# A change to a kernel

A Trainium2 kernel in raw Bass. Each change is traced through the code before it is run; then its result is given, and at the end why.

## The inputs

From the reference program:

~~~python
kernel_name = 'mk_metaformer_d2_conv_nchw128_r4_e8d652'
~~~

The reference program's inputs, by name, type and shape:

~~~text
x: float32 [8, 32, 64, 64]
L0_conv_w1_real: float32 [32, 32, 32, 32]
L0_conv_w1_imag: float32 [32, 32, 32, 32]
L0_conv_w2_real: float32 [32, 32, 32, 32]
L0_conv_w2_imag: float32 [32, 32, 32, 32]
L0_ffn_gate_w: float32 [16, 32]
L0_ffn_gate_b: float32 [16]
L0_ffn_weight1: float32 [16, 33, 128]
L0_ffn_weight2: float32 [16, 129, 32]
L1_conv_w_d: float32 [32, 32, 9]
L1_conv_b_d: float32 [32]
L1_conv_w_u: float32 [32, 32, 9]
L1_conv_b_u: float32 [32]
L1_conv_w_r: float32 [32, 32, 9]
L1_conv_b_r: float32 [32]
L1_conv_w_l: float32 [32, 32, 9]
L1_conv_b_l: float32 [32]
L1_ffn_gate_w: float32 [16, 32]
L1_ffn_gate_b: float32 [16]
L1_ffn_weight1: float32 [16, 33, 128]
L1_ffn_weight2: float32 [16, 129, 32]
~~~

## The kernel

This version passes the check below. Parts that the changes do not touch are left out, as marked.

~~~python
from contextlib import ExitStack
import numpy as np
import concourse.bass as bass
from concourse import mybir
B, C, H, W = 8, 32, 64, 64
P = 128
BL, BH = P // C, B * C // P
TOK = H * W
KY = W // 2
NE, NHID = 16, 128
Q = 4
HO = H // Q
TAPS = 9
NT = TOK // P
BANK = 512
NW = 4
WRUN = W // NW
MO = P // 2
CHAINS = ((0, 4), (4, 8))
OC = P // 2
SEEDS = ((0, 1), (1, 2))
KYC = 4
NCH = KY // KYC
X8 = H // 2 // Q
WCOLS = 2 * X8 * KYC * 2 * C
NF = BH * TOK
LN_C_EPS, LN_T_EPS = (1e-6, 1e-6), 1e-5
MASKED = -3.0e38
F32 = mybir.dt.float32
BF16 = mybir.dt.bfloat16
ALU = mybir.AluOpType
ACT = mybir.ActivationFunctionType
AX_X = mybir.AxisListType.X
def build_kernel(nc, x_in, dft, wspec, conv_w, conv_b, gate_w, gate_b, w1, w2, b2, own, out):
    with ExitStack() as ctx:
        def sb(name, shape, dt=F32):
            return ctx.enter_context(nc.sbuf_tensor(name, shape, dt))
        def sem(name):
            return ctx.enter_context(nc.semaphore(name))
        RA, RB, RCD = sb("RA", [P, NF]), sb("RB", [P, NF]), sb("RCD", [P, 2 * NF])
        RC, RD = RCD[:, 0:NF], RCD[:, NF:2 * NF]
        RE = sb("RE", [P, 3 * WCOLS])
        PS = ctx.enter_context(nc.psum_tensor("PS", [P, 8, BANK], F32))
# ... lines 44 to 47 left out
        convb_sb = sb("convb_sb", [P, 4])
        gate_sb = sb("gate_sb", [P, 2, BL * NE])
        proj = sb("proj", [P, 2, P + BL * NE])
        gateb_sb = sb("gateb_sb", [P, 2])
        w1_sb = sb("w1_sb", [C + 1, NE, NHID])
        w2_sb, b2_sb = sb("w2_sb", [P, 2, NE, C]), sb("b2_sb", [C, 2, NE])
        eps_sb = sb("eps_sb", [P, 2])
        sums, std, rstd = sb("sums", [P, 256]), sb("std", [P, 256]), sb("rstd", [P, 256])
        cand, top8 = sb("cand", [P, 4 * 8]), sb("top8", [P, 8])
        negmax, expsum, rsum = sb("negmax", [P, 1]), sb("expsum", [P, 1]), sb("rsum", [P, 1])
        ones = sb("ones", [1, C])
        rs_row, rs_rep = sb("rs_row", [1, P]), sb("rs_rep", [C, P])
        pooled = sb("pooled", [C + 1, B, NE])
        hid = sb("hid", [P, NE, B])
        eout = sb("eout", [C, B, NE])
        espread = sb("espread", [P, B, C])
        warm = sb("warm", [P, P], BF16)
        s_x = [sem(f"x_loaded{i}") for i in range(8)]
        s_dft, s_par = sem("dft_loaded"), sem("params_loaded")
        s_w1 = [sem(f"w1_loaded{i}") for i in range(2)]
        s_wc = [sem(f"wspec_loaded{i}") for i in range(3)]
        s_xr = sem("x_reloaded")
        s_set, s_zero = sem("memsets_done"), sem("xb_zeroed")
        s_gp, s_gpc = sem("gate_projected"), sem("gate_copied")
        s_cen, s_sq, s_sum = sem("ln_centred"), sem("squared"), sem("summed")
        s_xc, s_sqp = sem("centred_copied"), sem("squared_pool")
        s_std, s_rec, s_nrm = sem("std_ready"), sem("rstd_ready"), sem("ln_normed")
        s_full, s_da, s_dd = sem("group_full"), sem("group_drained_act"), sem("group_drained_dve")
        s_f2, s_xba, s_xbd = sem("spectrum_full"), sem("xb_written_act"), sem("xb_written_dve")
        s_mix, s_ma, s_md = sem("mixed"), sem("mix_drained_act"), sem("mix_drained_dve")
        s_t0, s_t1 = sem("products_re_turned"), sem("products_im_turned")
        s_tmp, s_comb = sem("products_im_copied"), sem("products_combined")
        s_tf, s_td = sem("turned_full"), sem("turned_drained")
        s_df, s_dr = sem("dft_h_full"), sem("dft_h_drained")
        s_if1, s_res = sem("image_full"), sem("residual_added")
        s_pr, s_lg = sem("projected"), sem("logits_scaled")
        s_ld, s_pm = sem("logits_drained"), sem("top8_of_quarter")
        s_mx, s_nm, s_rep = sem("top8_found"), sem("negmax_ready"), sem("top8_replaced")
        s_exp, s_rs, s_msk = sem("exps_ready"), sem("rsum_ready"), sem("weights_masked")
        s_ord = sem("weights_ordered")
        s_wt, s_wtd = sem("weights_turned"), sem("weights_scaled")
        s_rt, s_rr = sem("rsum_turned"), sem("rsum_row_copied")
        s_rb, s_rp = sem("rsum_spread"), sem("rsum_rep_copied")
        s_pl, s_pc = sem("pooled_full"), sem("pooled_copied")
        s_h, s_g = sem("hidden_full"), sem("gelu_done")
        s_o, s_ob = sem("experts_full"), sem("experts_biased")
        s_ot, s_os = sem("experts_turned"), sem("experts_spread")
        s_sc, s_ad = sem("scatter_full"), sem("scatter_added")
        s_ff, s_fd = sem("follower_full"), sem("follower_drained")
        s_st, s_cv = sem("state_ready"), sem("conv_ready")
        s_seed, s_arc, s_pad = sem("bias_in_bank"), sem("row_archived"), sem("state_zeroed")
        s_bits, s_arl = sem("banks_written"), sem("last_rows_archived")
        s_ph = [sem(f"columns_in{j}") for j in range(Q)]
        s_php = [sem(f"columns_in_pool{j}") for j in range(Q)]
        s_co = [sem(f"conv_out{i}") for i in range(NW)]
        s_cop = sem("conv_out_pool")
        s_x3, s_x3d, s_out = sem("conv_added_pool"), sem("conv_added_dve"), sem("stored")
        N_SET, N_PAR = 5, 7
        def blk(region, n):
            return region[:, n * P:(n + 1) * P]
        def banks(b0, nb):
            return PS[:, b0:b0 + nb, :].rearrange("p k c -> p (k c)")
        XB = RB[:, :].rearrange("p (s x z r q b) -> p s x z r q b", s=2, x=X8, z=2 * KYC, r=2, q=Q)
        Z = RCD[:, :].rearrange("p (c x w n) -> p c x w n", c=NCH, x=X8, w=2)
        V = RA[:, :].rearrange("p (c x a r n) -> p c x a r n", c=NCH, x=X8, a=2, r=2)
        V_of_b = RA[:, :].rearrange("p (c m b) -> p c m b", c=NCH, b=B)
        WR = RE[:, :].rearrange("p (s a x y n) -> p s a x y n", s=3, a=2, x=X8, y=KYC)
        imtmp = RE[:, 0:2 * 1024].rearrange("p (s n) -> p s n", s=2)
        square = RE[:, 2 * WCOLS:3 * WCOLS].rearrange("p (s n) -> p s n", s=2)
        LT = RD[:, 0:TOK].rearrange("p (t h n) -> p t h n", h=BH, t=NT)
        L = (RB[:, 0:TOK], RC[:, 0:TOK])
        L2, E = RD[:, 0:TOK], RD[:, TOK:2 * TOK]
        WTOK = RE[:, 0:WCOLS].rearrange("p (t n) -> p t n", t=NT)
        XW = RD.rearrange("p (i b o v) -> p i b o v", i=Q, b=B, o=HO)
        XV = RE[:, 0:NF].rearrange("p (j b o v) -> p j b o v", j=Q, b=B, o=HO)
        XF = RB[:, :].rearrange("p (v j b o) -> p (v j) b o", v=HO, j=Q, b=B)
        CO = RD.rearrange("p (k i w t o) -> p k i w t o", k=NW, i=Q, w=WRUN, t=BH)
        X3 = RA[:, :].rearrange("p (k t i w o) -> p k t i w o", k=NW, t=BH, i=Q, w=WRUN)
        state = RE[:, 2 * WCOLS + 3072:2 * WCOLS + 3072 + 4 * B * (HO + 2)].rearrange(
            "p (s b v) -> p s b v", s=4, b=B)
        def by_run(ap, k):
            return ap.rearrange("p (o i w) -> p i w o", o=HO, i=Q)[:, :, W - WRUN * (k + 1):W - WRUN * k, :]
        G_T1 = 0
        G_LT = (8, 12)
        LN0, EX0 = (0, 16), (8, 24)
        POOL_GROUPS = (1, 3, 5)
        LNS, EXS = (0, 13), (8, 21)
        def slot(j):
            return banks(2 * (j % 4), 2)
        def wait_drained(eng, j):
            eng.wait_ge(s_da, j // 2 + 1)
            if j >= 1:
                eng.wait_ge(s_dd, (j + 1) // 2)
        def wait_one_drained(eng, j):
            eng.wait_ge(s_dd if j % 2 else s_da, j // 2 + 1)
        def turn_slot(g):
            return banks(2 * (g % 2), 2)
        def dft_slot(g):
            return banks(4 + 2 * (g % 2), 2)
        def f1_pairs(g, i):
            o = RC.rearrange("p (t k r h) -> p t h r k", t=BH, k=KY, r=2)[:, g // 4, 16 * (g % 4):16 * (g % 4) + 16]
            return [(o, i.rearrange("p (h r k) -> p h r k", r=2, k=KY))]
        def t1_pairs(j):
            g = j - G_T1
            return [(RA[:, 1024 * g:1024 * g + 1024], slot(j))]
        def xb_pairs(c, first):
            pairs = []
            for bl in (first, first + 1):
                for q in range(Q):
                    i = PS[C * bl:C * bl + C, 2 * (c % 2):2 * (c % 2) + 2, :].rearrange(
                        "p h (z q r x) -> p q h z r x", q=Q, r=2, x=X8)
                    o = XB[C * q:C * q + C, c % 2, :, :, :, q].rearrange("p x z r (h b) -> p b h z r x", h=BH)
                    pairs.append((o[:, bl], i[:, q]))
            return pairs
        def z_bank(c, k):
            return RCD[:, 2048 * c + BANK * k:2048 * c + BANK * (k + 1)]
        def t2_pairs(c):
            pairs = []
            for bh in range(BH):
                o = RB[:, :].rearrange("p (t k b o) -> p t b k o", t=BH, k=KY, b=BL)[:, bh, :, KYC * c:KYC * c + KYC]
                i = turn_slot(c)[:, BANK * bh:BANK * (bh + 1)].rearrange("p (b y o) -> p b y o", b=BL, y=KYC)
                pairs.append((o, i))
            return pairs
        def if2_pairs(g):
            o = RD.rearrange("p (t h r k) -> p t k r h", t=BH, h=H, r=2)[:, g % 2, 8 * (g // 2):8 * (g // 2) + 8]
            return [(o, dft_slot(g).rearrange("p (k r h) -> p k r h", k=8, r=2))]
        def t3_pairs(g):
            return [(RB[:, 1024 * g:1024 * g + 1024], turn_slot(g))]
        def xw_pairs(g, i):
            i = i.rearrange("p (b o i v) -> p i b o v", b=BL, o=4, i=Q)
            return [(XW[:, k, :, 4 * (g % 4):4 * (g % 4) + 4, :].rearrange("p (b t) o v -> p t b o v", t=BH)[:, g // 4],
                     i[:, k]) for k in range(Q)]
        FED = (5, 9)
        def ln_slot(g):
            return banks(2 * (g % 4), 2)
        def lt_pair(l, j):
            g = j - G_LT[l]
            if l == 0:
                return L[0][:, 1024 * g:1024 * g + 1024], slot(j)
            return by_run(L[1], g), slot(j).rearrange("p (i w o) -> p i w o", i=Q, w=WRUN)
        def part(x, l, g):
            if l == 0:
                return x[:, 1024 * g:1024 * g + 1024]
            return x.rearrange("p (h w) -> p h w", w=W)[:, :, W - WRUN * (g + 1):W - WRUN * g]
        CW = (E, RC[:, TOK:2 * TOK])
        def centred(l, g):
            return RB[:, 1024 * (7 - g):1024 * (8 - g)] if l else RA[:, 1024 * g:1024 * g + 1024]
        def row_count(s, t):
            return 127 * (s // 2) + 63 * (s % 2) + t + 1
        def state_count(s, t, c):
            return len(CHAINS) * (row_count(s, t) - 1) + c + 1
        def seed_of(c):
            return next(i for i, (c0, c1) in enumerate(SEEDS) if c0 <= c < c1)
        def state_slot(s, u):
            return (u + 3 * (s % 2)) % 4
        def conv_bank(s, u, c):
            b0, b1 = CHAINS[c]
            c0, c1 = SEEDS[seed_of(c)]
            bank = 2 * c0 + (s + u + 1) % 2 * (c1 - c0) + c - c0
            return PS[:, bank, 0:(b1 - b0) * HO].rearrange("p (b v) -> p b v", v=HO)
        def archive_row(eng, s, q, u):
            eng.wait_ge(s_st, state_count(s, Q * q + u, len(CHAINS) - 1))
            return row_at(DST[s], s, q, u), state[:, state_slot(s, u), :, 1:1 + HO]
        def row_at(image, s, q, u):
            if s % 2:
                q, u = HO - 1 - q, Q - 1 - u
            if image is XF:
                return XF[:, Q * q + u]
            if image is XW:
                return XW[:, u, :, q, :]
            return XV[:, u, :, :, q]
        SRC, DST = (XW, XW, XV, XF), (XW, XW, XF, XF)
        MOVED = (5, 5, 4, 2)
        def on_pool(n, m):
            return m == 3 or (m == 2 and n % 2 == 0)
        def wait_columns(eng, j):
            share = sum(on_pool(j, i) for i in range(Q))
            eng.wait_ge(s_ph[j], 16 * (Q * len(MOVED) - share))
            eng.wait_ge(s_php[j], 16 * share)
        def move_rows(eng, n, mine, sems):
            o1 = HO - sum(MOVED[:n])
            o0 = o1 - MOVED[n]
            eng.wait_ge(s_arc, 63 + 63 - Q * o0)
            for j in range(Q):
                for i in range(Q):
                    if mine(j, i):
                        eng.dma_start(XV[C * i:C * i + C, j, :, o0:o1, :],
                                      XW[C * j:C * j + C, i, :, o0:o1, :]).then_inc(sems[j], 16)
        def move_columns(eng, v0, v1, mine, done):
            k = NW - 1 - v0 // (HO // NW)
            w0 = Q * v0 % WRUN
            eng.wait_ge(s_arl, 63 - Q * v0)
            for i in range(Q):
                for bl in range(BL):
                    if mine(i, bl):
                        eng.dma_start(CO[C * bl:C * bl + C, k, i, w0:w0 + Q * (v1 - v0)],
                                      XF[C * i:C * i + C, Q * v0:Q * v1, BH * bl:BH * bl + BH, :]
                                      ).then_inc(done, 16)
        def add_conv(eng, k, bh, done):
            eng.tensor_tensor(X3[:, k, bh], CO[:, k, :, :, bh], by_run(RC[:, TOK * bh:TOK * (bh + 1)], k),
                              ALU.add).then_inc(done, 1)
        block = ctx.enter_context(nc.Block())
        @block.sync
        def _(sp):
            for g in range(8):
                sp.dma_start(RA[:, 1024 * g:1024 * g + 1024], x_in[:, 1024 * g:1024 * g + 1024]).then_inc(s_x[g], 16)
            for c in range(2):
                sp.dma_start(RE[:, WCOLS * c:WCOLS * (c + 1)], wspec[c]).then_inc(s_wc[c], 16)
            for o, i in ((conv_sb, conv_w), (convb_sb, conv_b), (gate_sb, gate_w), (gateb_sb, gate_b),
                         (w2_sb, w2), (b2_sb, b2), (own_sb, own)):
                sp.dma_start(o[:], i).then_inc(s_par, 16)
            sp.dma_start(w1_sb[:], w1[0]).then_inc(s_w1[0], 16)
            for c in range(2, NCH):
                if c == 2:
                    sp.wait_ge(s_sum, 8)
                else:
                    sp.wait_ge(s_mix, 4 * (c - 2))
                sp.dma_start(RE[:, WCOLS * (c % 3):WCOLS * (c % 3 + 1)], wspec[c]).then_inc(s_wc[c % 3], 16)
            sp.wait_ge(s_t0, NCH)
            sp.wait_ge(s_t1, NCH)
            sp.dma_start(RC, x_in).then_inc(s_xr, 16)
            sp.wait_ge(s_h, 1)
            sp.dma_start(w1_sb[:], w1[1]).then_inc(s_w1[1], 16)
            for n in range(len(MOVED)):
                move_rows(sp, n, lambda j, i: n < len(MOVED) - 1 or not on_pool(j, i), s_ph)
            for k in range(3):
                move_columns(sp, 12 - 4 * k, 16 - 4 * k, lambda i, bl: True, s_co[k])
            move_columns(sp, 0, 4, lambda i, bl: not on_pool(i, bl), s_co[3])
            for i in range(2 * NW):
                halves = out.rearrange("p (k t a n) -> p k a t n", k=NW, t=BH, a=2)
                done = RA[:, :].rearrange("p (k t a n) -> p k a t n", k=NW, t=BH, a=2)
                sp.wait_ge(s_ad, 16 + 2 * (i + 1))
                sp.dma_start(halves[:, i // 2, i % 2], done[:, i // 2, i % 2]).then_inc(s_out, 16)
            sp.wait_ge(s_out, 16 * 2 * NW)
        @block.gpsimd
        def _(pool):
            pool.memset(RB[:, :], 0.0).then_inc(s_zero, 1)
            def squares(l):
                for g in POOL_GROUPS:
                    pool.wait_ge(s_xc, 8 * l + g + 1)
                    pool.wait_ge(s_sum, EX0[l] + g - 1)
                    xc = centred(l, g)
                    pool.tensor_tensor(square[:, 1, 0:1024], xc, xc, ALU.mult).then_inc(s_sqp, 1)
            squares(0)
            pool.memset(state, 0.0).then_inc(s_pad, 1)
            def archive(s, q, u):
                o, i = archive_row(pool, s, q, u)
                pool.tensor_copy(o, i).then_inc(s_arc, 1)
            for s in range(3):
                if s == 2:
                    move_rows(pool, len(MOVED) - 1, on_pool, s_php)
                    wait_columns(pool, 0)
                    pool.tensor_copy(XF[:, 0], XV[:, 0, :, :, 0])
                for r in range(1, H):
                    archive(s, r // Q, r % Q)
            for k in range(NW - 2):
                pool.wait_ge(s_co[k], 16 * Q * BL)
                for bh in range(BH):
                    add_conv(pool, k, bh, s_x3)
            move_columns(pool, 0, 4, on_pool, s_cop)
            squares(1)
        @block.tensor
        def _(pe):
            def group(j, ins, rhs):
                for n, lhs in enumerate(ins):
                    if rhs is None:
                        m = pe.transpose(blk(slot(j), n), lhs, ident)
                    else:
                        m = pe.matmul(blk(slot(j), n), lhs, rhs, start=True, stop=True)
                m.then_inc(s_full, 1)
            def centre_group(ln, g):
                if ln == 0:
                    pe.wait_ge(s_x[g], 16)
                else:
                    pe.wait_ge(s_ad, 2 * g + 2 if g < 2 else 16)
                if g >= 4:
                    pe.wait_ge(s_fd, 8 * ln + g - 3)
                for n in range(8):
                    if ln == 0:
                        src = blk(RA, 8 * g + n)
                    else:
                        first = 1024 * g + BANK * (n // Q)
                        src = RC[:, first + n % Q:first + BANK:Q]
                    m = pe.matmul(blk(ln_slot(g), n), src, centre, start=True, stop=True)
                m.then_inc(s_cen, 1)
            def norm_tokens(ln, follow):
                def follower(g):
                    pe.wait_ge(s_nrm, 8 * ln + g + 1)
                    follow(g).then_inc(s_ff, 1)
                if ln == 1:
                    follower(0)
                for g in range(2 * ln, 4):
                    centre_group(ln, g)
                for g in range(ln, 8):
                    follower(g)
                    if 1 <= g < 5:
                        centre_group(ln, g + 3)
            def keep_warm(bank, n):
                for _ in range(n):
                    pe.matmul(PS[:, bank, 0:P], warm[:, :], warm[:, :], start=True, stop=True)
# ... lines 348 to 350 left out
            def dft_w(g):
                for n in range(8):
                    m = pe.matmul(blk(ln_slot(g), n), blk(RD, 8 * g + n), fwd_w, start=True, stop=True)
                return m
# ... lines 355 to 357 left out
            for l in range(2):
                m = pe.matmul(PS[:, 6 + l, 0:BL * NE], centre, gate_sb[:, l, :], start=True, stop=True)
            m.then_inc(s_gp, 1)
            for g in range(8):
# ... lines 362 to 366 left out
            def spectrum(c):
# ... lines 368 to 371 left out
                if c >= 2:
                    pe.wait_ge(s_xbd, c - 1)
                    pe.wait_ge(s_xba, c - 1)
                for bh in range(BH):
                    for y in range(KYC):
                        m = pe.matmul(blk(PS[:, 2 * (c % 2) + bh, :], y), blk(RA, bh * KY + c * KYC + y), fwd_h,
                                      start=True, stop=True)
                m.then_inc(s_f2, 1)
            def mix(c):
# ... lines 381 to 383 left out
                for k in range(4):
                    if c >= 1:
                        pe.wait_ge(s_md if k < 2 else s_ma, 2 * (c - 1) + k % 2 + 1)
                    for n in range(8):
                        x, y = divmod(8 * k + n, KYC)
# ... lines 389 to 401 left out
            for c in range(NCH):
                if c == 0:
                    pe.wait_ge(s_xbd, NCH)
                    pe.wait_ge(s_xba, NCH)
                pe.wait_ge(s_md, 2 * NCH if c else 2)
                pe.wait_ge(s_ma, 2 * NCH if c else 2)
                for w, full, read in ((1, s_t1, s_tmp), (0, s_t0, s_comb)):
                    if c >= 2:
# ... lines 410 to 414 left out
            def turn(g, ins):
                for n, lhs in enumerate(ins):
                    m = pe.transpose(blk(turn_slot(g), n), lhs, ident)
                m.then_inc(s_tf, 1)
            def turn_spectrum(c):
                pe.wait_ge(s_comb, max(c + 1, NCH - 1))
                if c >= 2:
                    pe.wait_ge(s_td, c - 1)
                turn(c, [V_of_b[:, c, :, b] for b in range(B)])
            def dft_h(g):
                pe.wait_ge(s_td, 2 * (g // 2) + 2)
                if g >= 2:
                    pe.wait_ge(s_dr, g - 1)
                for n in range(8):
                    m = pe.matmul(blk(dft_slot(g), n), blk(RB, KY * (g % 2) + 8 * (g // 2) + n), inv_h,
                                  start=True, stop=True)
                m.then_inc(s_df, 1)
# ... lines 432 to 440 left out
            def turn_image(g):
                if g == 0:
                    pe.wait_ge(s_dr, 7)
                if g == 4:
                    pe.wait_ge(s_dr, 8)
                pe.wait_ge(s_td, 8 + max(g - 1, 0))
                turn(g, [blk(RD, 8 * g + n) for n in range(8)])
            def dft_w_back(g):
                pe.wait_ge(s_td, 8 + g + 1)
                if g < 2:
                    pe.wait_ge(s_dr, 7 + g)
                else:
                    pe.wait_ge(s_res, g - 1)
                for n in range(8):
                    m = pe.matmul(blk(dft_slot(g), n), blk(RB, 8 * g + n), inv_w, start=True, stop=True)
                m.then_inc(s_if1, 1)
            turn_image(0)
            turn_image(1)
            for g in range(8):
                dft_w_back(g)
                if g + 2 < 8:
                    turn_image(g + 2)
            def experts(l):
                if l == 0:
                    pe.wait_ge(s_gpc, 2)
                    pe.wait_ge(s_res, 6)
                    keep_warm(0, 16)
                    pe.wait_ge(s_res, 8)
                if l == 1:
                    pe.wait_ge(s_st, state_count(3, H - 1, len(CHAINS) - 1))
                for g in range(8):
                    if l == 1:
                        if g < 4:
                            pe.wait_ge(s_x3, 2 * (g // 2) + 2)
                        else:
                            pe.wait_ge(s_x3d, g - 3)
                    if g >= 2:
                        pe.wait_ge(s_xc, 8 * l + g - 1)
                    for n in range(8):
                        t, bh = 8 * (g // 2) + n, g % 2
                        src = blk(RC, bh * NT + t) if l == 0 else blk(RA, 8 * g + n)
                        m = pe.matmul(PS[:, 4 * (g % 2) + n // 2, 192 * (n % 2):192 * (n % 2) + 192], src,
                                      proj[:, l, :], start=True, stop=True)
                    m.then_inc(s_pr, 1)
                for g in range(4):
                    pe.wait_ge(s_lg, 8 * l + 2 * g + 2)
                    if g % 2 == 0:
                        pe.wait_ge(s_xc, 8 * l + 7 + g // 2)
                    group(G_LT[l] + g, [LT[:, 8 * g + n].rearrange("p h n -> p (h n)") for n in range(8)], None)
                pe.wait_ge(s_ld, 4 * l + 4)
                keep_warm(0, 110)
                pe.wait_ge(s_rs, l + 1)
                pe.transpose(PS[0:1, 6, 0:P], rsum[:, :], ident).then_inc(s_rt, 1)
                def pool_tokens(g):
                    pe.wait_ge(s_wtd, 4 * l + g + 1)
                    for t in range(8 * g, 8 * g + 8):
                        for bh in range(BH):
                            xc = blk(centred(l, 2 * (t // 8) + bh), t % 8)
                            for a in range(2):
                                own_rows = slice(MO * a, MO * (a + 1))
                                own_cols = slice(MO * bh + 2 * NE * a, MO * bh + 2 * NE * (a + 1))
                                m = pe.matmul(PS[own_rows, 4 + bh, own_cols], xc[:, own_rows], WTOK[:, t, own_cols],
                                              start=(t == 0), stop=(t == NT - 1))
                    return m
                for g in range(4):
                    pe.wait_ge(s_ord if l else s_msk, g + 1)
                    if g >= 2:
                        pe.wait_ge(s_wtd, 4 * l + g - 1)
                    for n in range(8):
                        m = pe.transpose(blk(banks(2 * (g % 2), 2), n), blk(CW[l], 8 * g + n), ident)
                    m.then_inc(s_wt, 1)
                    if g < 2:
                        keep_warm(7, 14)
                    if g == 1 + 2 * l:
                        pe.wait_ge(s_rr, l + 1)
                        pe.matmul(PS[0:C, 7, 0:P], ones[:, :], rs_row[:, :], start=True, stop=True).then_inc(s_rb, 1)
                    if g >= 1:
                        pool_tokens(g - 1)
# ... lines 519 to 521 left out
                pe.wait_ge(s_w1[l], 16)
                for e in range(NE):
                    for a in range(2):
                        units = slice(MO * a, MO * (a + 1))
# ... lines 526 to 529 left out
                pe.wait_ge(s_g, l + 1)
                for e in range(NE):
                    m = pe.matmul(PS[0:C, 7, B * e:B * e + B], w2_sb[:, l, e, :], hid[:, e, :], start=True, stop=True)
                m.then_inc(s_o, 1)
# ... lines 534 to 539 left out
                for k in range(16):
                    if k >= 4:
                        pe.wait_ge(s_ad, 16 * l + k - 3)
                    if l == 0:
                        bh, ch = divmod(k, 8)
                    else:
                        ch, bh = divmod(k, 2)
                    rhs = CW[l][:, ch * BANK:(ch + 1) * BANK]
                    pe.matmul(PS[:, 4 + k % 4, :], espread[:, BL * bh:BL * bh + BL, :].rearrange("p b o -> p (b o)"), rhs,
                              start=True, stop=True).then_inc(s_sc, 1)
                    if l == 0 and k in FED:
                        centre_group(1, FED.index(k))
            experts(0)
            def turn_rows(g):
                for n in range(8):
                    bl, hb = divmod(n, 2)
                    m = pe.transpose(blk(ln_slot(g), n), blk(RA, 8 * g + BL * hb + bl), ident)
                return m
            norm_tokens(1, turn_rows)
# ... lines 559 to 564 left out
                def step(q, u):
                    for c, (b0, b1) in enumerate(CHAINS):
                        pe.wait_ge(s_st, state_count(s, Q * q + u - 1, c))
                        if c == SEEDS[seed_of(c)][0]:
                            pe.wait_ge(s_seed, len(SEEDS) * (63 * s + Q * q + u - 1) + seed_of(c) + 1)
                        for d in range(3):
                            prev = state[:, state_slot(s, u - 1), b0:b1, d:d + HO]
                            for o in range(0, P, OC):
                                m = pe.matmul(conv_bank(s, u, c)[o:o + OC], conv_sb[:, s, d, o:o + OC], prev,
                                              start=False, stop=(d == 2), skip_group_check=True)
                        m.then_inc(s_cv, 1)
# ... lines 576 to 579 left out
        def _(act):
            act.dma_start(dft_sb[:], dft).then_inc(s_dft, 16)
            def root(n, first, width, eps):
                act.wait_ge(s_sum, n + 1)
                act.activation(std[:, first:first + width], sums[:, first:first + width], ACT.Sqrt, bias=eps,
                               scale=1.0 / C).then_inc(s_std, 1)
            def norm_tokens(ln, pairs):
                def drain_follower(g):
                    act.wait_ge(s_ff, 8 * ln + g + 1)
                    for o, i in pairs(g, ln_slot(g)):
                        m = act.copy(o, i)
                    m.then_inc(s_fd, 1)
                for g in range(8):
# ... lines 593 to 597 left out
                    if LN0[ln] + g >= 2:
                        act.wait_ge(s_sum, LN0[ln] + g - 1)
                    act.activation(square[:, g % 2, 0:1024], ln_slot(g), ACT.Square).then_inc(s_sq, 1)
                    if ln == 1 and g < 2:
                        root(LN0[1] + g, 32 * g, 32, eps_sb[:, 0:1])
# ... lines 603 to 607 left out
            def drain(j, pairs):
                act.wait_ge(s_full, j + 1)
                for o, i in pairs(j):
                    m = act.copy(o, i)
                m.then_inc(s_da, 1)
# ... lines 613 to 616 left out
            def spread(c):
                act.wait_ge(s_f2, c + 1)
                if c == 0:
                    act.wait_ge(s_zero, 1)
                if c >= 2:
                    act.wait_ge(s_mix, 4 * (c - 1))
                for o, i in xb_pairs(c, 2):
                    m = act.copy(o, i)
                m.then_inc(s_xba, 1)
# ... lines 626 to 643 left out
            def experts(l):
                for g in range(8):
                    act.wait_ge(s_pr, 8 * l + g + 1)
                    xc = PS[:, 4 * (g % 2):4 * (g % 2) + 4, 0:384].rearrange("p k (j n) -> p k j n", j=2)[:, :, :, 0:P]
                    t0, bh = 8 * (g // 2), g % 2
                    raw = PS[:, 4 * (g % 2):4 * (g % 2) + 4, 0:384].rearrange("p k (j n) -> p k j n", j=2)[:, :, :, P:]
                    act.copy(LT[:, t0:t0 + 8, bh, :].rearrange("p (k j) n -> p k j n", j=2), raw)
                    if g not in POOL_GROUPS:
                        act.wait_ge(s_sum, EX0[l] + g - 1)
                        act.activation(square[:, g % 2, 0:1024].rearrange("p (k j n) -> p k j n", k=4, j=2), xc,
                                       ACT.Square).then_inc(s_sq, 1)
                    act.copy(centred(l, g).rearrange("p (k j n) -> p k j n", k=4, j=2), xc).then_inc(s_xc, 1)
                    if g >= 1:
                        root(EX0[l] + g - 1, 32 * (g - 1), 32, eps_sb[:, 1:2])
                root(EX0[l] + 7, 224, 32, eps_sb[:, 1:2])
                for j in range(G_LT[l], G_LT[l] + 4):
                    act.wait_ge(s_full, j + 1)
# ... lines 661 to 664 left out
                if l == 1:
                    for k in range(NW):
                        act.wait_ge(s_msk, 4 + k + 1)
                        act.copy(CW[1][:, 1024 * k:1024 * k + 1024].rearrange("p (i w o) -> p i w o", i=Q, w=WRUN),
                                 by_run(E, k)).then_inc(s_ord, 1)
                        if k == 0:
                            act.wait_ge(s_rt, l + 1)
                            act.copy(rs_row[:, :], PS[0:1, 6, 0:P]).then_inc(s_rr, 1)
                else:
                    act.wait_ge(s_rt, l + 1)
                    act.copy(rs_row[:, :], PS[0:1, 6, 0:P]).then_inc(s_rr, 1)
# ... lines 676 to 682 left out
            def seed(s, u, i):
                c0, c1 = SEEDS[i]
                n = (CHAINS[c0][1] - CHAINS[c0][0]) * HO
                first = 2 * c0 + (s + u + 1) % 2 * (c1 - c0)
                banks_of = PS[:, first:first + c1 - c0, 0:n]
                act.copy(banks_of, convb_sb[:, s:s + 1].unsqueeze(2).to_broadcast([P, c1 - c0, n])).then_inc(s_seed, 1)
            act.wait_ge(s_bits, 1)
            for u in (1, 2):
                for i in range(len(SEEDS)):
                    seed(0, u, i)
            for s in range(4):
                def step(q, u, after):
                    if after < 4:
                        for i, (c0, c1) in enumerate(SEEDS):
                            act.wait_ge(s_st, state_count(s, Q * q + u, c1 - 1))
                            seed(after, u if after == s else u - 1, i)
                    if s == 3:
                        o, i = archive_row(act, s, q, u)
                        act.copy(o, i).then_inc(s_arl, 1)
                for r in range(1, H):
                    step(r // Q, r % Q, s if r < H - 2 else s + 1)
            experts(1)
        @block.vector
        def _(dve):
# ... lines 707 to 711 left out
            def norm_tokens(ln):
                def total(g):
                    dve.wait_ge(s_sq, LNS[ln] + g + 1)
                    dve.tensor_reduce(sums[:, 32 * g:32 * g + 32],
                                      square[:, g % 2, 0:1024].rearrange("p (a c) -> p a c", c=C), AX_X,
                                      ALU.add).then_inc(s_sum, 1)
                def norm(g):
                    r = rstd[:, 32 * g:32 * g + 32]
                    dve.wait_ge(s_std, LN0[ln] + g + 1)
                    dve.reciprocal(r, std[:, 32 * g:32 * g + 32]).then_inc(s_rec, 1)
                    dve.wait_ge(s_rec, LN0[ln] + g + 1)
                    if ln == 0:
                        m = dve.tensor_tensor(RD[:, 1024 * g:1024 * g + 1024].rearrange("p (a c) -> p a c", c=C),
                                              ln_slot(g).rearrange("p (a c) -> p a c", c=C),
                                              r.unsqueeze(2).to_broadcast([P, 32, C]), ALU.mult)
                    else:
                        for hb in range(2):
                            k = slice(BANK * hb, BANK * (hb + 1))
                            m = dve.tensor_tensor(
                                RA[:, 1024 * g:1024 * g + 1024][:, k].rearrange("p (b j c) -> p j b c", b=BL, j=Q),
                                ln_slot(g)[:, k].rearrange("p (j b c) -> p j b c", b=BL, j=Q),
                                r[:, 16 * hb:16 * hb + 16].rearrange("p (j b) -> p j b", b=BL).unsqueeze(3)
                                .to_broadcast([P, Q, BL, C]), ALU.mult)
                    m.then_inc(s_nrm, 1)
                def add_experts(first, last):
                    for k in range(first, last):
                        x2 = RC[:, BANK * k:BANK * (k + 1)]
                        dve.wait_ge(s_sc, k + 1)
                        dve.tensor_tensor(x2, PS[:, 4 + k % 4, :], x2, ALU.add).then_inc(s_ad, 1)
                if ln == 0:
# ... lines 742 to 747 left out
                    norm(2)
                else:
                    add_experts(0, FED[0] + 1)
                    total(0)
# ... lines 752 to 763 left out
            def drain(j, pairs):
                dve.wait_ge(s_full, j + 1)
                for o, i in pairs(j):
                    m = dve.tensor_copy(o, i)
                m.then_inc(s_dd, 1)
            norm_tokens(0)
            dve.wait_ge(s_gp, 1)
            dve.tensor_copy(proj[:, :, P:], PS[:, 6:8, 0:BL * NE]).then_inc(s_gpc, 1)
            for j in range(G_T1 + 1, G_T1 + 8, 2):
                drain(j, t1_pairs)
            def spread(c):
                dve.wait_ge(s_f2, c + 1)
                if c == 0:
                    dve.wait_ge(s_zero, 1)
                if c >= 2:
                    dve.wait_ge(s_mix, 4 * (c - 1))
                for o, i in xb_pairs(c, 0):
                    m = dve.tensor_copy(o, i)
                m.then_inc(s_xbd, 1)
            spread(0)
            for c in range(NCH):
                if c + 1 < NCH:
                    spread(c + 1)
                for k in (0, 1):
                    dve.wait_ge(s_mix, 4 * c + k + 1)
                    dve.tensor_copy(z_bank(c, k), PS[:, 4 + k, :]).then_inc(s_md, 1)
            dve.tensor_copy(proj[:, :, 0:P], centre.unsqueeze(1).to_broadcast([P, 2, P])).then_inc(s_gpc, 1)
            for c in range(NCH):
                dve.wait_ge(s_t0, c + 1)
                dve.wait_ge(s_tmp, c + 1)
                by_re = banks(4 * (c % 2), 2).rearrange("p (x a r n) -> p x a r n", x=X8, a=2, r=2)
                by_im = imtmp[:, c % 2, :].rearrange("p (x a r n) -> p x a r n", x=X8, a=2, r=2)
                dve.tensor_tensor(V[:, c, :, :, 0, :], by_re[:, :, :, 0, :], by_im[:, :, :, 1, :], ALU.subtract)
                dve.tensor_tensor(V[:, c, :, :, 1, :], by_re[:, :, :, 1, :], by_im[:, :, :, 0, :],
                                  ALU.add).then_inc(s_comb, 1)
            for g in range(8):
                dve.wait_ge(s_df, g + 1)
                for o, i in if2_pairs(g):
                    m = dve.tensor_copy(o, i)
                m.then_inc(s_dr, 1)
            dve.wait_ge(s_xr, 16)
            for g in range(8):
                dve.wait_ge(s_if1, g + 1)
                x1 = RC[:, 1024 * g:1024 * g + 1024]
                dve.tensor_tensor(x1, dft_slot(g), x1, ALU.add).then_inc(s_res, 1)
            def experts(l):
                def total(g):
                    if g in POOL_GROUPS:
                        dve.wait_ge(s_sqp, 3 * l + g // 2 + 1)
                    else:
                        dve.wait_ge(s_sq, EXS[l] + (g + 1) // 2 + 1)
                    dve.tensor_reduce(sums[:, 32 * g:32 * g + 32],
                                      square[:, g % 2, 0:1024].rearrange("p (a c) -> p a c", c=C), AX_X,
                                      ALU.add).then_inc(s_sum, 1)
                def scale(g):
                    t0, bh = 8 * (g // 2), g % 2
                    r = rstd[:, :].rearrange("p (t h b) -> p h t b", h=BH, b=BL)[:, bh, t0:t0 + 8, :]
                    dve.wait_ge(s_std, EX0[l] + g + 1)
                    dve.reciprocal(r, std[:, 32 * g:32 * g + 32].rearrange("p (t b) -> p t b", b=BL)
                                   ).then_inc(s_rec, 1)
                    dve.wait_ge(s_rec, EX0[l] + g + 1)
                    lt = LT[:, t0:t0 + 8, bh, :].rearrange("p t (b e) -> p t b e", e=NE)
                    dve.tensor_tensor(lt, lt, r.unsqueeze(3).to_broadcast([P, 8, BL, NE]), ALU.mult).then_inc(s_lg, 1)
                if l == 1:
                    dve.wait_ge(s_co[NW - 2], 16 * Q * BL)
                    add_conv(dve, NW - 2, 0, s_x3d)
                    add_conv(dve, NW - 2, 1, s_x3d)
                total(0)
                for g in range(8):
                    if g < 7:
                        total(g + 1)
                    scale(g)
                    if l == 1 and g == 2:
                        share = sum(on_pool(i, bl) for i in range(Q) for bl in range(BL))
                        dve.wait_ge(s_cop, 16 * share)
                        dve.wait_ge(s_co[NW - 1], 16 * (Q * BL - share))
                        add_conv(dve, NW - 1, 0, s_x3d)
                        add_conv(dve, NW - 1, 1, s_x3d)
                for g in range(4):
                    dve.wait_ge(s_ld, 4 * l + g + 1)
                    dve.max(cand[:, 8 * g:8 * g + 8], part(L[l], l, g)).then_inc(s_pm, 1)
                dve.wait_ge(s_pm, 4 * l + 4)
                dve.max(top8[:, :], cand[:, :]).then_inc(s_mx, 1)
                dve.wait_ge(s_mx, l + 1)
                dve.tensor_scalar(negmax[:, :], top8[:, 0:1], -1.0, None, ALU.mult).then_inc(s_nm, 1)
                dve.match_replace(L2, top8[:, :], L[l], MASKED).then_inc(s_rep, 1)
                dve.wait_ge(s_exp, l + 1)
                dve.reciprocal(rsum[:, :], expsum[:, :]).then_inc(s_rs, 1)
                dve.wait_ge(s_rep, l + 1)
                def mask(g):
                    left, chosen = (part(x, l, g) for x in (L2, E))
                    dve.scalar_tensor_tensor(out=chosen, in0=left, scalar=MASKED / 2, in1=chosen,
                                             op0=ALU.is_le, op1=ALU.mult).then_inc(s_msk, 1)
                def weigh(g):
                    dve.wait_ge(s_wt, 4 * l + g + 1)
                    dve.tensor_tensor(WTOK[:, 8 * g:8 * g + 8, :].rearrange("p t (b e) -> p (t b) e", e=NE),
                                      banks(2 * (g % 2), 2).rearrange("p (a e) -> p a e", e=NE),
                                      rstd[:, 64 * g:64 * g + 64].unsqueeze(2).to_broadcast([P, 64, NE]),
                                      ALU.mult).then_inc(s_wtd, 1)
                mask(0)
                mask(1)
# ... lines 865 to 877 left out
                for b in range(B):
                    bh, bl = divmod(b, BL)
                    m = dve.tensor_tensor(pooled[0:C, b, :], PS[C * bl:C * bl + C, 4 + bh, NE * b:NE * b + NE],
                                          rs_rep[:, NE * b:NE * b + NE], ALU.mult)
                m.then_inc(s_pc, 1)
                dve.wait_ge(s_o, l + 1)
                dve.tensor_tensor(eout[:, :, :].rearrange("p b e -> p e b"),
                                  PS[0:C, 7, 0:P].rearrange("p (e b) -> p e b", b=B),
                                  b2_sb[:, l, :].unsqueeze(2).to_broadcast([C, NE, B]), ALU.add).then_inc(s_ob, 1)
                dve.wait_ge(s_ot, l + 1)
                dve.scalar_tensor_tensor(out=espread[:, :, :],
                                         in0=PS[:, 4, 0:C].unsqueeze(1).to_broadcast([P, B, C]),
                                         scalar=rsum[:, :], in1=own_sb[:, :].unsqueeze(2).to_broadcast([P, B, C]),
                                         op0=ALU.mult, op1=ALU.mult).then_inc(s_os, 1)
                if l == 1:
                    for k in range(16):
                        dve.wait_ge(s_sc, 16 + k + 1)
                        run, half, bh = k // 4, k // 2 % 2, k % 2
                        x4 = RA[:, 2048 * run + 1024 * bh + BANK * half:2048 * run + 1024 * bh + BANK * (half + 1)]
                        dve.tensor_tensor(x4, PS[:, 4 + k % 4, :], x4, ALU.add).then_inc(s_ad, 1)
            experts(0)
            norm_tokens(1)
            for s in range(4):
                if s % 2 == 0:
                    if s == 0:
                        dve.wait_ge(s_pad, 1)
                        dve.wait_ge(s_fd, 16)
                    else:
                        wait_columns(dve, 0)
                    for b0, b1 in CHAINS:
                        dve.tensor_copy(state[:, 0, b0:b1, 1:1 + HO], row_at(SRC[s], s, 0, 0)[:, b0:b1, :]).then_inc(s_st, 1)
                else:
                    dve.wait_ge(s_arc, 63 * (s - 1) + 62)
                def step(q, u):
                    for c, (b0, b1) in enumerate(CHAINS):
                        r = Q * q + u
                        dve.wait_ge(s_cv, len(CHAINS) * (63 * s + r - 1) + c + 1)
                        if c == 0 and s == 3 and r > Q:
                            dve.wait_ge(s_arl, r - Q)
                        elif c == 0 and 63 * s + r > Q:
                            dve.wait_ge(s_arc, 63 * s + r - Q)
                        dve.scalar_tensor_tensor(out=state[:, state_slot(s, u), b0:b1, 1:1 + HO], in0=conv_bank(s, u, c),
                                                 scalar=0.0, in1=row_at(SRC[s], s, q, u)[:, b0:b1, :],
                                                 op0=ALU.max, op1=ALU.add).then_inc(s_st, 1)
# ... lines 922 to 926 left out
def dft_tables():
    f = np.float64
    centre = np.eye(P, dtype=f) - np.kron(np.eye(BL), np.full((C, C), 1.0 / C))
    w, ky = np.arange(W), np.arange(KY)
    a = 2 * np.pi * np.outer(w, ky) / W
# ... lines 932 to 945 left out
def banded(w):
    m = np.zeros((Q, C, 3, Q, C), w.dtype)
    for d in range(3):
        for i in range(Q):
            for j in range(Q):
                k = Q * (d - 1) + i - j + TAPS // 2
                if 0 <= k < TAPS:
                    m[i, :, d, j, :] = w[:, :, k].T
    return m.reshape(P, 3, P)
def kernel(**inputs):
    import concourse.bacc as bacc
    from concourse.bass_utils import run_bass_kernel_spmd
    a = {k: np.asarray(v) for k, v in inputs.items()}
    x = a["x"].reshape(BH, BL, C, TOK).transpose(1, 2, 0, 3).reshape(P, NF)
    ws = np.stack([np.stack([a[f"L0_conv_w{n}_{p}"] for p in ("real", "imag")]) for n in (1, 2)])
    ws = ws.reshape(2, 2, C, C, Q, X8, NCH, KYC).transpose(6, 4, 2, 0, 5, 7, 1, 3).reshape(NCH, P, WCOLS)
    conv_w = np.stack([banded(a[f"L1_conv_w_{s}"]) for s in "durl"], 1)
    conv_b = np.stack([np.tile(a[f"L1_conv_b_{s}"], Q) for s in "durl"], 1)
    gate = np.zeros((BL, C, 2, BL, NE), np.float32)
    for l in range(2):
        for b in range(BL):
            gate[b, :, l, b, :] = a[f"L{l}_ffn_gate_w"].T
    gate_b = np.stack([np.tile(a[f"L{l}_ffn_gate_b"], B) for l in range(2)], 1)
    w1 = np.stack([a[f"L{l}_ffn_weight1"].transpose(1, 0, 2) for l in range(2)])
    w2 = np.stack([a[f"L{l}_ffn_weight2"][:, :NHID].transpose(1, 0, 2) for l in range(2)], 1)
    b2 = np.stack([a[f"L{l}_ffn_weight2"][:, NHID].T for l in range(2)], 1)
    own = np.repeat(np.eye(B, dtype=np.float32), NE, 0)
    arrays = {"x_in": x, "dft": dft_tables(), "wspec": ws, "conv_w": conv_w, "conv_b": conv_b,
              "gate_w": gate.reshape(P, 2, BL * NE), "gate_b": gate_b, "w1": w1, "w2": w2, "b2": b2, "own": own}
    arrays = {k: np.ascontiguousarray(v) for k, v in arrays.items()}
    nc = bacc.Bacc("TRN2", target_bir_lowering=False, num_devices=1)
    args = [nc.dram_tensor(k, v.shape, F32, kind="ExternalInput").ap() for k, v in arrays.items()]
    args.append(nc.dram_tensor("out", (P, NF), F32, kind="ExternalOutput").ap())
    build_kernel(nc, *args)
    r = run_bass_kernel_spmd(nc, [arrays], core_ids=[0])
    y = np.asarray(r.results[0]["out"])
    y = y.reshape(BL, C, NW, BH, Q, WRUN, HO)[:, :, ::-1].transpose(3, 0, 1, 6, 4, 2, 5)
    return np.ascontiguousarray(y.reshape(B, C, H, W))
~~~

## The check

Each version is built for the chip and then run in the instruction-level simulator with its race detector on. The run must end, and the outputs must be finite and agree with the reference within bounds. A version can fail by a data race, a semaphore race, a deadlock, NaN or inf, wrong values, a read of memory that it has not written, or a refusal by the build. The simulator fills memory that was never written with NaN and refuses most reads of bytes that still belong to an earlier tile. The race detector takes semaphore waits and drains, with what follows from them, as order. Queue order serves between TensorE's matmuls and transposes, except in the row-tile case below; on another engine it does not order a compute instruction's write after an earlier compute instruction's read, whatever the distance. It also counts as data races, when nothing orders them, two engines on one PSUM bank and 32-partition quadrant, reads included; two matmuls from different row tiles of one tiling mode into one bank and quadrant; and two Pool instructions in which different Q7 cores both read or both write the same 16 partitions, the cores being counted from each operand's start partition. A wait on an engine's compute instruction covers its earlier compute instructions. Most reads of SBUF or PSUM bytes last written under another tensor's name are refused, padding included.

## Change 1, to the kernel above

~~~diff
--- before.py
+++ after.py
@@ -80,7 +80,7 @@
         s_tf, s_td = sem("turned_full"), sem("turned_drained")
         s_df, s_dr = sem("dft_h_full"), sem("dft_h_drained")
         s_if1, s_res = sem("image_full"), sem("residual_added")
-        s_pr, s_lg = sem("projected"), sem("logits_scaled")
+        s_pr, s_lg, s_lgd = sem("projected"), sem("logits_scaled_pool"), sem("logits_scaled_dve")
         s_ld, s_pm = sem("logits_drained"), sem("top8_of_quarter")
         s_mx, s_nm, s_rep = sem("top8_found"), sem("negmax_ready"), sem("top8_replaced")
         s_exp, s_rs, s_msk = sem("exps_ready"), sem("rsum_ready"), sem("weights_masked")
@@ -190,6 +190,10 @@
                 return x[:, 1024 * g:1024 * g + 1024]
             return x.rearrange("p (h w) -> p h w", w=W)[:, :, W - WRUN * (g + 1):W - WRUN * g]
         CW = (E, RC[:, TOK:2 * TOK])
+        def logits(g):
+            return LT[:, 8 * (g // 2):8 * (g // 2) + 8, g % 2, :].rearrange("p t (b e) -> p t b e", e=NE)
+        def rstd_of(g):
+            return rstd[:, :].rearrange("p (t h b) -> p h t b", h=BH, b=BL)[:, g % 2, 8 * (g // 2):8 * (g // 2) + 8, :]
         def centred(l, g):
             return RB[:, 1024 * (7 - g):1024 * (8 - g)] if l else RA[:, 1024 * g:1024 * g + 1024]
         def row_count(s, t):
@@ -282,13 +286,20 @@
         @block.gpsimd
         def _(pool):
             pool.memset(RB[:, :], 0.0).then_inc(s_zero, 1)
-            def squares(l):
-                for g in POOL_GROUPS:
+            def gate_groups(l):
+                for g in range(7):
+                    if g >= 1:
+                        pool.wait_ge(s_rec, EX0[l] + g)
+                        pool.tensor_tensor(logits(g - 1), logits(g - 1),
+                                           rstd_of(g - 1).unsqueeze(3).to_broadcast([P, 8, BL, NE]),
+                                           ALU.mult).then_inc(s_lg, 1)
+                    if g not in POOL_GROUPS:
+                        continue
                     pool.wait_ge(s_xc, 8 * l + g + 1)
                     pool.wait_ge(s_sum, EX0[l] + g - 1)
                     xc = centred(l, g)
                     pool.tensor_tensor(square[:, 1, 0:1024], xc, xc, ALU.mult).then_inc(s_sqp, 1)
-            squares(0)
+            gate_groups(0)
             pool.memset(state, 0.0).then_inc(s_pad, 1)
             def archive(s, q, u):
                 o, i = archive_row(pool, s, q, u)
@@ -305,7 +316,7 @@
                 for bh in range(BH):
                     add_conv(pool, k, bh, s_x3)
             move_columns(pool, 0, 4, on_pool, s_cop)
-            squares(1)
+            gate_groups(1)
         @block.tensor
         def _(pe):
             def group(j, ins, rhs):
@@ -483,7 +494,10 @@
                                       proj[:, l, :], start=True, stop=True)
                     m.then_inc(s_pr, 1)
                 for g in range(4):
-                    pe.wait_ge(s_lg, 8 * l + 2 * g + 2)
+                    if g < 3:
+                        pe.wait_ge(s_lg, 6 * l + 2 * g + 2)
+                    else:
+                        pe.wait_ge(s_lgd, 2 * l + 2)
                     if g % 2 == 0:
                         pe.wait_ge(s_xc, 8 * l + 7 + g // 2)
                     group(G_LT[l] + g, [LT[:, 8 * g + n].rearrange("p h n -> p (h n)") for n in range(8)], None)
@@ -816,18 +830,13 @@
                                       square[:, g % 2, 0:1024].rearrange("p (a c) -> p a c", c=C), AX_X,
                                       ALU.add).then_inc(s_sum, 1)
                 def scale(g):
-                    t0, bh = 8 * (g // 2), g % 2
-                    r = rstd[:, :].rearrange("p (t h b) -> p h t b", h=BH, b=BL)[:, bh, t0:t0 + 8, :]
                     dve.wait_ge(s_std, EX0[l] + g + 1)
-                    dve.reciprocal(r, std[:, 32 * g:32 * g + 32].rearrange("p (t b) -> p t b", b=BL)
+                    dve.reciprocal(rstd_of(g), std[:, 32 * g:32 * g + 32].rearrange("p (t b) -> p t b", b=BL)
                                    ).then_inc(s_rec, 1)
-                    dve.wait_ge(s_rec, EX0[l] + g + 1)
-                    lt = LT[:, t0:t0 + 8, bh, :].rearrange("p t (b e) -> p t b e", e=NE)
-                    dve.tensor_tensor(lt, lt, r.unsqueeze(3).to_broadcast([P, 8, BL, NE]), ALU.mult).then_inc(s_lg, 1)
-                if l == 1:
-                    dve.wait_ge(s_co[NW - 2], 16 * Q * BL)
-                    add_conv(dve, NW - 2, 0, s_x3d)
-                    add_conv(dve, NW - 2, 1, s_x3d)
+                    if g >= 6:
+                        dve.wait_ge(s_rec, EX0[l] + g + 1)
+                        dve.tensor_tensor(logits(g), logits(g), rstd_of(g).unsqueeze(3).to_broadcast([P, 8, BL, NE]),
+                                          ALU.mult).then_inc(s_lgd, 1)
                 total(0)
                 for g in range(8):
                     if g < 7:
~~~

### Trace

1. The diff, hunk by hunk.
 - Semaphores: `s_lg` is renamed "logits_scaled_pool", and a new `s_lgd` is "logits_scaled_dve".
 - Helpers: `logits(g)` views LT (RD[:, 0:TOK]) and `rstd_of(g)` views `rstd`.
 - Pool: `squares` becomes `gate_groups`, looping g over 0..6. For g >= 1 it waits on `s_rec`, multiplies logits(g-1) by rstd_of(g-1) and increments `s_lg`. For g in (1, 3, 5) it then does the square as before.
 - Pool tail: the second call becomes `gate_groups(1)`.
 - PE: the transposes of LT wait on `s_lg` at 6l+2g+2 for g < 3, else on `s_lgd` at 2l+2.
 - DVE: `scale` keeps the reciprocal for every g and the multiply only for g = 6 and 7. The block at the start of l == 1 is removed: a wait on `s_co[NW - 2]` and two `add_conv(dve, NW - 2, ...)` on `s_x3d`.

2. Helper indices. The old `scale` used t0 = 8*(g//2), bh = g%2 and `LT[:, t0:t0 + 8, bh, :]`. The new `logits(g)` gives the same elements, and `rstd_of(g)` equals the old `r`. For g = 0 it is t = 0..7 of half 0; for g = 3, t = 8..15 of half 1; for g = 7, t = 24..31 of half 1. The views match.

3. Are the new Pool operands legal? LT is in RD, hence SBUF, and `rstd` is SBUF. The Trainium skill's PSUM page bars GpSimd from PSUM, and no PSUM operand appears here. The shapes are [P, 8, BL, NE] against a broadcast [P, 8, BL, NE]. All operands start at partition 0, so each Q7 core works on its own 16 partitions throughout.

4. Who writes logits(g-1) before Pool reads it? ACT does `act.copy(LT[:, t0:t0 + 8, bh, :]...)` for group g-1, and issues `root(EX0[l] + g - 1, ...)` for group g-1 one trip later. Pool's `pool.wait_ge(s_rec, EX0[l] + g)` is met by the DVE reciprocal of group g-1. That reciprocal waited on `s_std` at EX0+g, whose increment lies behind ACT's LT copy in ACT's order. At l = 0, g = 1 the value is 9, the reciprocal of group 0. So both operands are written and ordered when the wait passes.

5. Does PE see scaled logits? Pool increments `s_lg` six times per layer, for logits 0..5. PE g = 0 waits for 2 (logits 0 and 1), g = 1 for 4, g = 2 for 6; in layer 1 the values are 8, 10 and 12. DVE increments `s_lgd` for groups 6 and 7, so g = 3 waits for 2 and then 4. The counts cover what is read.

6. Can Pool's new wait be met in the order in which the engines issue? Run layer 0 with EX0[0] = 8.
 - DVE after `norm_tokens(0)` has raised `s_rec` to 8. That body is partly left out, but its waits are LN0+g+1 = 1..8, and `scale` counts on from EX0+1 = 9.
 - DVE enters `experts(0)`: `total(0)` waits for ACT's square of group 0, which needs only `s_pr` and the `s_sum` history, so it proceeds and `s_sum` rises.
 - DVE loop g = 0: `if g < 7: total(g + 1)` comes first, so it runs `total(1)`. Since 1 is in POOL_GROUPS, it executes `dve.wait_ge(s_sqp, 3 * l + g // 2 + 1)` with value 1. `scale(0)` stands behind it.
 - Pool loop g = 0: no multiply, and 0 is not in POOL_GROUPS, so `continue`.
 - Pool loop g = 1: first `pool.wait_ge(s_rec, EX0[l] + g)`, value 9. Only then come the logits multiply, the waits on `s_xc` and `s_sum`, and the square that raises `s_sqp` to 1.

7. Follow the pair. `s_rec` reaches 9 only through the reciprocal in `scale(0)`. In DVE program order this is after `total(1)`, which needs `s_sqp` >= 1. `s_sqp` reaches 1 only through Pool's square of group 1, which sits in Pool's queue behind the wait for `s_rec` >= 9. No other line increments `s_sqp`. The queues cannot step over their own waits, so the two engines wait on each other on every schedule. In the old code Pool's square had no wait on `s_rec`, so `total(1)` could be satisfied before `scale(0)`.

8. Does a spare increment break the cycle? `s_rec` is incremented in `norm` and in `scale`. If `norm_tokens(0)` gave more than 8, the old `dve.wait_ge(s_rec, EX0[l] + g + 1)` would no longer mean the reciprocal just issued; the printed numbering LN0 = 0, EX0 = 8, LN0[1] = 16 gives exactly 8 per phase. Nothing spare exists.

9. Removed DVE block, continued briefly. Pool still loops `for k in range(NW - 2)`, that is k = 0 and 1, and DVE later adds only NW - 1 = 3. Run 2 of X3 has no writer left. Moreover PE at l = 1 waits `s_x3d` at g-3: 1, 2, 3, 4 for g = 4..7. The remaining adds give only 2, so PE at g = 6 would wait for 3 for ever, after reading stale RA bytes for g = 4 and 5. This is a second hang, in layer 1, that the first one hides.

10. Could a race appear before layer 0's hang? Everything before `gate_groups(0)`'s first wait is unchanged: the memset of RB, the norm, spectrum and residual phases. Pool's first new access to LT or `rstd` stands behind the wait that never passes. The only changed instruction that is reached is that wait, and the renamed semaphore is not incremented. Nothing new is touched by two engines.

11. Weighing. The circular wait of steps 6 and 7 is certain and comes first: DVE stops on `s_sqp` >= 1 and Pool on `s_rec` >= 9, in the first expert layer. The missing run-2 adds would give another hang later, with stale data before it. The forecast is that the simulator stops with instructions waiting for ever, before any output is compared.

Verdict before the run: it deadlocks (chance of passing: 2 in 100).

### Result

The version deadlocked.

~~~text
DeadlockException: Deadlock detected!
simulate(): machine quiescent with 65 timeline(s) still parked — deadlock:
  core 0 I-2169: parked on SemWait { wait: SyncWait { sync_type: semaphore, id: 123, ant_name: Some("centred_copied"), wait_mode: sem_ge_imm, wait_value: Some(4), wait_reg: None }, receive_overhead_ns: 29 }
  core 0 I-232: parked on SemWait { wait: SyncWait { sync_type: semaphore, id: 126, ant_name: Some("rstd_ready"), wait_mode: sem_ge_imm, wait_value: Some(9), wait_reg: None }, receive_overhead_ns: 35 }
  core 0 I-7666: parked on SemWait { wait: SyncWait { sync_type: semaphore, id: 122, ant_name: Some("summed"), wait_mode: sem_ge_imm, wait_value: Some(10), wait_reg: None }, receive_overhead_ns: 8 }
[cut]
~~~

## Trying a fix

Steps 6 and 7 found this fault: I-232 is Pool on `rstd_ready` 9; "summed" 10 and "centred_copied" 4 stall ACT's root and PE behind it, and DVE's line is cut. Pool must square before multiplying. Step 9's missing run-2 adds are mended too.

~~~diff
--- before.py
+++ after.py
@@ -289,4 +289,9 @@
             def gate_groups(l):
                 for g in range(7):
+                    if g in POOL_GROUPS:
+                        pool.wait_ge(s_xc, 8 * l + g + 1)
+                        pool.wait_ge(s_sum, EX0[l] + g - 1)
+                        xc = centred(l, g)
+                        pool.tensor_tensor(square[:, 1, 0:1024], xc, xc, ALU.mult).then_inc(s_sqp, 1)
                     if g >= 1:
                         pool.wait_ge(s_rec, EX0[l] + g)
@@ -294,10 +299,4 @@
                                            rstd_of(g - 1).unsqueeze(3).to_broadcast([P, 8, BL, NE]),
                                            ALU.mult).then_inc(s_lg, 1)
-                    if g not in POOL_GROUPS:
-                        continue
-                    pool.wait_ge(s_xc, 8 * l + g + 1)
-                    pool.wait_ge(s_sum, EX0[l] + g - 1)
-                    xc = centred(l, g)
-                    pool.tensor_tensor(square[:, 1, 0:1024], xc, xc, ALU.mult).then_inc(s_sqp, 1)
             gate_groups(0)
             pool.memset(state, 0.0).then_inc(s_pad, 1)
@@ -838,4 +837,8 @@
                         dve.tensor_tensor(logits(g), logits(g), rstd_of(g).unsqueeze(3).to_broadcast([P, 8, BL, NE]),
                                           ALU.mult).then_inc(s_lgd, 1)
+                if l == 1:
+                    dve.wait_ge(s_co[NW - 2], 16 * Q * BL)
+                    add_conv(dve, NW - 2, 0, s_x3d)
+                    add_conv(dve, NW - 2, 1, s_x3d)
                 total(0)
                 for g in range(8):
~~~

With the square first, `total(g + 1)` gets its count before `scale(g)`, and Pool's multiply of logits(g) waits only on a reciprocal that can then issue. The restored adds bring `s_x3d` to 4, as PE expects. The multiplies on Pool stay, with PE's waits at 2, 4, 6 and 8, 10, 12. The remaining risk is a race with an instruction in the left-out lines, which looks small because the transposes still follow both semaphores. Chance of passing: 91 in 100.

The patched version passed the check.

The run confirms that the two hunks together pass; neither was tested alone, and the patched version was not run on a chip. The reorder cures the circular wait and keeps six of each layer's eight multiplies on Pool. The restored block undoes the removal of run 2's adds from DVE. Looping Pool over `range(NW - 1)`, with PE's `s_x3` and `s_x3d` waits recounted, is another place for them (not run).

## Why change 1 failed

The deciding rule comes from the Trainium skill's PSUM page: VectorE and GpSimd queues are strict FIFO, so a wait holds back everything behind it, including the increment that it needs itself. Before the change Pool's square waited only on `s_xc` and `s_sum`, neither of which needed `scale` of the group before. A chip would hang too, because the same in-order queues hold the same waits (not run).

The trace in hindsight. The verdict was right; steps 6 and 7 decided it. Step 8's count of eight `s_rec` increments rested on a partly left-out `norm_tokens`; the result settles it, since the wait for 9 stayed unmet. Step 9's second fault holds by count: two `s_x3d` increments remain against PE's waits of 1 to 4 in layer 1. It was never reached in the failing run, so its hang is not run. The patched version does not have it, since both `add_conv(dve, NW - 2, ...)` calls and their wait on `s_co[NW - 2]` are restored.

To carry over. When work moves to another engine and its new wait is placed ahead of work already in that queue, trace whether the awaited increment itself needs that later work, from the first trip on. When a block is removed, count the semaphore increments it took with it against the waits that remain.
